# A change to a kernel

A Trainium2 kernel in raw Bass. Each change is traced through the code before it is run; then its result is given, and at the end why.

## The inputs

From the reference program:

~~~python
kernel_name = 'mk_seq_preln_d1_jaxref_r4_938cf9'
~~~

The reference program's inputs, by name, type and shape:

~~~text
L0_attn_hidden_states: float32 [8, 512, 512]
L0_attn_wq_a: float32 [384, 512]
L0_attn_q_norm_w: float32 [384]
L0_attn_wq_b: float32 [3072, 384]
L0_attn_wkv_a: float32 [192, 512]
L0_attn_kv_norm_w: float32 [128]
L0_attn_wkv_b: float32 [4096, 128]
L0_attn_wo: float32 [512, 2048]
L0_ffn_gate_w: float32 [512, 1536]
L0_ffn_up_w: float32 [512, 1536]
L0_ffn_down_w: float32 [1536, 512]
L0_ffn_gate_scale: float32 [1536]
L0_ffn_up_scale: float32 [1536]
L0_ffn_down_scale: float32 [512]
~~~

## The kernel

This version passes the check below. Parts that the changes do not touch are left out, as marked.

~~~python
from contextlib import ExitStack
import concourse.bass as bass
import numpy as np
from concourse import mybir
F32 = mybir.dt.float32
F16 = mybir.dt.float16
F8 = mybir.dt.float8e4
I32 = mybir.dt.int32
U16 = mybir.dt.uint16
ALU = mybir.AluOpType
ACT = mybir.ActivationFunctionType
AX_X = mybir.AxisListType.X
P = 128
B, S, H = 8, 512, 512
NH = 16
# ... lines 16 to 19 left out
NT = S // P
# ... lines 21 to 25 left out
EPS_RMS = 1e-6
XS = 2.0**6
WS = 2.0**8
QS = 2.0**6
# ... lines 30 to 35 left out
EXP_SCALE = float(1.0 / np.sqrt(DQK) / (SQ * KS))
LN_BOOST = float(np.log(PBOOST))
PROJ = 1.0 / (XS * WS)
QDOWN = SQ / (QS * WS)
# ... lines 40 to 48 left out
N_ROT = 2 * NT
N_ROT_FFN = 5
RSQRT_MAGIC = 0x5F3759DF
RSQRT_OPS = 12
RMS_N = RSQRT_OPS + 1
def build(nc, x, w_a, w_pe, w_nope, w_k, w_v, w_o, norm_cols, kv_norm_row, w_ffn,
          gate_scale, up_scale, down_scale, ident_d, cos_d, sin_d, out):
    ctx = ExitStack()
    with ctx:
        def sb(name, shape, dt):
            return ctx.enter_context(nc.sbuf_tensor(name, shape, dt))
        def sem(name):
            return ctx.enter_context(nc.semaphore(name))
# ... lines 62 to 77 left out
        ss = sb("ss", [P, NT, 2], F32)
        rs_v = sb("rs_v", [P, 8], F32)
        rs_y = sb("rs_y", [P, 8], F32)
        rs_t = sb("rs_t", [P, 8], F32)
        rs_x = sb("rs_x", [P, NT], F32)
        rs_s = sb("rs_s", [P, NT, 2], F32)
# ... lines 84 to 90 left out
        def carve(at, dt, *shape):
            size = {F32: 4, F16: 2, F8: 1, U16: 2}[dt]
            n = int(np.prod(shape))
            assert at % 4 == 0 and n * size % 4 == 0 and at + n * size <= ARENA_B, (at, shape)
            v = arena[:, at // 4:(at + n * size) // 4]
            if dt is not F32:
                v = v.bitcast(dt)
            if len(shape) == 1:
                return v
            names = "abcde"[:len(shape)]
            return v.rearrange(f"p ({' '.join(names)}) -> p {' '.join(names)}",
                               **{c: s for c, s in zip(names, shape)})
# ... lines 103 to 150 left out
        XN = carve(o_xn, F32, NT, H)
# ... lines 152 to 154 left out
        assert at[0] <= ARENA_B, at[0]
# ... lines 156 to 168 left out
        f_clip = carve(o_misc + 4 * FC, F16, FC)
        def f_set(c):
            return c % 2 + (2 if c >= NC_HEADS else 0)
        bank = [ctx.enter_context(nc.psum_tensor(f"bank{i}", [P, 512], F32)) for i in range(4, 8)]
        SC = ctx.enter_context(nc.psum_tensor("scores", [P, 4, 512], F32))
        BQ, BC, BO, BT = bank
        OBANK = (BO, BT, BC, BO)
        RBANK = (BO[:, :], BT[:, :])
        SETUP_KBANK = (BQ, BT, BC, BO)
        KBANK = (SC[:, 0], SC[:, 1], BQ, BT)
        QBANK = (BQ, BQ, SC[:, 2], SC[:, 3])
        def any_bank(n):
            return SC[:, n, :] if n < 4 else bank[n - 4][:, :]
        s = {n: sem(n) for n in (
            "ld_id", "ld_const", "ld_a", "ld_pe", "ld_k", "ld_v", "ld_x", "ld_res", "ld_dsc",
            "stored", "turn", "c_id16", "c_cols", "k_scaled", "w_psum", "w_hi", "w_lo",
            "f_a", "f_aw", "f_b", "f_bw", "f_clip", "f_diff", "f_free",
            "ln_chain", "rms_chain", "k_chain",
            "ln1_chain", "x32", "xs", "xt1", "xn", "xtp", "xth", "xtl", "qkv", "ssq", "qn", "kn", "qtp", "ktp", "qth", "qtl",
            "kth", "ktl", "kvh", "kvl", "qsh", "qsl", "qt_t", "kt_t", "kr", "kph", "kpl", "kpp", "ka", "kb",
            "qpp", "rot4", "rot", "qpeh", "qpel",
            "lat", "qap", "qah", "qal", "mxr", "shift",
            "sp", "ex", "ph", "pl", "den", "rden", "ctp", "cth", "ctl", "outp", "outr",
            "gu", "th", "gt", "ft", "fh", "fl", "dn", "yt", "yo",
        )}
        f_ld = [sem(f"f_ld{i}") for i in range(2)]
        q1_t = [sem(f"q1_t{i}") for i in range(2)]
        p_t = [[sem(f"p_t{i}{h}") for h in range(2)] for i in range(2)]
        ld_x0 = [sem(f"ld_x0{t}") for t in range(NT)]
        ld_nope = [sem(f"ld_nope{q}") for q in range(4)]
        ld_o = [sem(f"ld_o{q}") for q in range(4)]
        class Chain:
            def __init__(self, eng, name, base):
                self.eng, self.sem, self.base, self.n = eng, s[name], base, 0
            def add(self, ins):
                self.n += 1
                ins.then_inc(self.sem, 1)
            def wait(self):
                self.eng.wait_ge(self.sem, self.base + self.n)
            def link(self, ins):
                self.add(ins)
                self.wait()
        def tile(t):
            return slice(t * P, (t + 1) * P)
# ... lines 213 to 225 left out
        def rot_buf(a, n):
            if n < N_ROT_FFN:
# ... lines 228 to 239 left out
        def _(sp):
            for t in range(NT):
                sp.dma_start(XN[:, t], x[0, tile(t)]).then_inc(ld_x0[t], 16)
            sp.dma_start(ident[:], ident_d).then_inc(s["ld_id"], 16)
            sp.dma_start(g_a, w_a).then_inc(s["ld_a"], 16)
            sp.dma_start(ncol[:], norm_cols).then_inc(s["ld_const"], 16)
            sp.dma_start(cosT[:], cos_d.rearrange("(t p) d -> p t d", p=P)).then_inc(s["ld_const"], 16)
            sp.dma_start(sinT[:], sin_d.rearrange("(t p) d -> p t d", p=P)).then_inc(s["ld_const"], 16)
            sp.dma_start(gsc[:], gate_scale).then_inc(s["ld_const"], 16)
            sp.dma_start(usc[:], up_scale).then_inc(s["ld_const"], 16)
            sp.dma_start(g_kn, kv_norm_row.broadcast_to((P, KL))).then_inc(s["ld_k"], 16)
            sp.dma_start(g_k, w_k).then_inc(s["ld_k"], 16)
            sp.dma_start(g_pe, w_pe).then_inc(s["ld_pe"], 16)
            for q in range(4):
                sp.dma_start(g_nope[:, 4 * q:4 * q + 4], w_nope[:, 4 * q:4 * q + 4]).then_inc(ld_nope[q], 16)
            sp.dma_start(g_v, w_v).then_inc(s["ld_v"], 16)
# ... lines 256 to 261 left out
            xb = x.rearrange("b (t p) d -> b p t d", p=P)
            ob = out.rearrange("b (t p) d -> b p t d", p=P)
            def rope_rows(i, par):
                if isinstance(i, int):
                    src = QPE[:, i].rearrange("p t d -> p (t d)")
                else:
                    src = QPE.rearrange("p h t d -> p (h t d)")[:, bass.ds(i * (NT * 2 * DR), NT * 2 * DR)]
                sp.sem_inc(s["turn"])
                sp.dma_start_transpose(Q1[:, par, :].rearrange("p (t q) -> p t q", t=NT), src).then_inc(q1_t[par], 16)
            def prob_rows_hi(g, par, half):
                two = slice(2 * half, 2 * half + 2)
                sp.wait_ge(s["ph"], NT * g + 2 * half + 2)
                sp.sem_inc(s["turn"])
                sp.dma_start_transpose(PT[:, par, 0, two].rearrange("p t k q -> p (t k) q"),
                                       PH[:, par, two, :].rearrange("p t k -> p (t k)")).then_inc(p_t[par][half], 16)
            def prob_rows_lo(g, par, half):
                two = slice(2 * half, 2 * half + 2)
                sp.wait_ge(s["pl"], 2 * g + half + 1)
# ... lines 280 to 292 stand in the diff
                    prob_rows_hi(g, par, 0)
                    prob_rows_lo(g, par, 0)
                    prob_rows_hi(g, par, 1)
                    prob_rows_lo(g, par, 1)
            def weight_chunk(c):
# ... lines 298 to 311 stand in the diff
                    two = slice(2 * half, 2 * half + 2)
                    sp.sem_inc(s["turn"])
                    sp.dma_start_transpose(XT1[:, p, two].rearrange("p t k q -> p (t k) q"),
                                           stg[:, p, two, :].rearrange("p t h -> p (t h)")).then_inc(s["xt1"], 16)
            def query_rows(b, half):
                two = slice(2 * half, 2 * half + 2)
                for p, made in enumerate(("qsh", "qsl")):
                    sp.wait_ge(s[made], b * NT + 2 * half + 2)
                    sp.sem_inc(s["turn"])
                    sp.dma_start_transpose(QT[:, p, two].rearrange("p t k q -> p (t k) q"),
                                           QHL[:, p, two, :].rearrange("p t n -> p (t n)")).then_inc(s["qt_t"], 16)
            def key_rows(b):
                sp.wait_ge(s["kvh"], b + 2)
                sp.wait_ge(s["kvl"], b + 2)
                sp.sem_inc(s["turn"])
                sp.dma_start_transpose(KT.rearrange("p a (t q) -> p (a t) q", t=NT),
                                       KV.rearrange("p a t k -> p (a t k)")).then_inc(s["kt_t"], 16)
                sp.wait_ge(s["kph"], b * 2 + 4)
                sp.wait_ge(s["kpl"], b + 2)
                sp.sem_inc(s["turn"])
                sp.dma_start_transpose(KAB.rearrange("p a (t q) -> p (a t) q", t=NT), KPE2).then_inc(s["kt_t"], 16)
            def batch(b, last, first=False):
                base = b * NH
                stg = STG_FIRST if first else STG
# ... lines 336 to 349 stand in the diff
                        for c in chunks_of(i):
                            if c + 2 < NC_HEADS:
                                weight_chunk(c + 2)
                sp.wait_ge(s["ctp"], (b + 1) * N_CT)
                sp.dma_start(DSC, down_scale.rearrange("(a d) -> a d", a=1).broadcast_to((P, H))).then_inc(s["ld_dsc"], 16)
                if first:
                    sp.wait_ge(s["qkv"], 2 * 2 * NT)
                    for c in range(NC_HEADS, NC_HEADS + 4):
                        weight_chunk(c)
                if not last:
                    query_rows(b, 0)
# ... lines 361 to 369 left out
                    sp.wait_ge(s["qpel"], (b + 1) * N_ROT + NT)
                    rope_rows(0, 0)
                    rope_rows(1, 1)
                for t in range(NT):
                    sp.wait_ge(s["yo"], b * NT + t + 1)
                    sp.dma_start(ob[bass.ds(b, 1), :, t].rearrange("a p d -> (a p) d"), XR[:, t]).then_inc(s["stored"], 16)
# ... lines 376 to 381 left out
            sp.dma_start(XR, x[0].rearrange("(t p) d -> p t d", p=P)).then_inc(s["ld_res"], 16)
# ... lines 383 to 387 left out
        def _(pe):
            def absorbed_weights(m):
# ... lines 390 to 392 left out
                if m < 3:
                    pe.wait_ge(s["lat"], 2 * m + 3)
# ... lines 395 to 401 left out
            def output_weights(h):
                if h == 0:
                    pe.wait_ge(s["kb"], 1)
                elif h == 1:
# ... lines 406 to 446 left out
            def rotated(a, n, dst):
                half, t = n // NT, n % NT
                for j in range(NQ):
                    m = mul3(pe, dst, lambda p: QT[:, p, t, j, :],
                             lambda p: WPE[:, p, j, half * 512:(half + 1) * 512], j == 0, j == NQ - 1)
                m.then_inc(s["qpp"], 1)
            def setup_keys_and_rotated():
                key_transposes()
                done = 0
                for n in range(N_ROT_FFN):
# ... lines 457 to 459 left out
                    while done < NH * (n + 1) // N_ROT_FFN:
# ... lines 461 to 465 left out
            def rotated_ahead(a, n):
                if n == 0:
                    pe.wait_ge(s["qt_t"], a * (2 * NT * 8))
                elif n > 1:
                    pe.wait_ge(s["rot4"], a * N_ROT + n - 1)
                rotated(a, n, RBANK[n % 2])
            def absorb(h, g):
# ... lines 473 to 476 left out
                else:
                    w = lambda p, j: WAB[:, p, :, :].rearrange("p h n -> p (h n)")[:, bass.ds(h * QL + j * P, P)]
# ... lines 479 to 481 left out
            def scores(b, pair, par):
# ... lines 483 to 485 left out
                for t in range(NT):
                    if not (isinstance(pair, int) and pair == 0 and par == 0):
                        pe.wait_ge(s["ph"], g * NT + (t - NT + 1))
                    elif isinstance(b, int) and b == 0:
                        pe.wait_ge(s["rot4"], N_ROT_FFN if t == 0 else t + 1)
                    else:
                        pe.wait_ge(s["yt"], b * NT + (t - NT + 1))
                    rows = slice(DR * (t % 2), DR * (t % 2) + DR)
# ... lines 494 to 497 left out
                    mul3(pe, dst, lambda p: QA[:, par, p, tile(t)], lambda p: KT[:, p, :], False, True).then_inc(s["sp"], 1)
            def values(b, pair, par):
# ... lines 500 to 502 left out
                for half in range(2):
                    pe.wait_ge(p_t[par][half], (b * (NH // 2) + pair + 1) * 32)
# ... lines 505 to 510 left out
            def last_values(b, last):
                pe.wait_ge(s["outr"], (b * NH + NH - 1) * NT)
                for half in range(2):
                    pe.wait_ge(p_t[1][half], (b + 1) * (NH // 2) * 32)
                    if half and not last:
                        pe.wait_ge(s["lat"], (b + 1) * (2 * NT) + 2)
                    dst = (BC, BQ)[half]
                    cols, two = slice(2 * half * P, 2 * half * P + 2 * P), slice(2 * half, 2 * half + 2)
                    for j in range(NT):
                        pe.matmul(dst[:, cols], lhsT=KV[:, 0, j, :], rhs=PT[:, 1, 0, two, j, :], start=(j == 0), stop=False)
                        pe.matmul(dst[:, cols], lhsT=KV[:, 1, j, :], rhs=PT[:, 1, 0, two, j, :], start=False, stop=False)
                        m = pe.matmul(dst[:, cols], lhsT=KV[:, 0, j, :], rhs=PT[:, 1, 1, two, j, :], start=False,
                                      stop=(j == NT - 1))
                    m.then_inc(s["ctp"], 1)
            def project_out(b, pair, par):
# ... lines 526 to 528 left out
                else:
                    w = lambda p: WVO[:, p, :, :].rearrange("p h n -> p (h n)")[:, bass.ds(h * H, H)]
# ... lines 531 to 544 left out
            def head_step(b, pair, par, first=False, ahead=True):
# ... lines 546 to 548 left out
                if ahead:
# ... lines 550 to 552 left out
            def attention(b, last, first):
                base = b * NH
# ... lines 555 to 560 left out
                rotated_ahead(b, N_ROT_FFN)
                scores(b, 0, 0)
                absorb(2, base + 2)
                for n in range(N_ROT_FFN + 1, N_ROT):
# ... lines 565 to 572 left out
                lat = (b + 1) * (2 * NT)
                if not last:
                    pe.wait_ge(s["xt1"], (b + 1) * 64)
                    pe.wait_ge(s["qal"], base + NH)
# ... lines 577 to 580 left out
                if not last:
                    pe.wait_ge(s["lat"], lat + 1)
                    latent("q", 1)
                project_out(b, final, 0)
                ph = (base + NH - 1) * NT
# ... lines 586 to 590 left out
                if not last:
# ... lines 592 to 595 left out
                    pe.wait_ge(s["lat"], lat + 2)
# ... lines 597 to 601 left out
            def ffn(b, last, first):
# ... lines 603 to 606 left out
                for t in range(NT):
                    if not last:
                        pe.wait_ge(s["lat"], (b + 1) * (2 * NT) + (3, 4, 5, 7)[t])
# ... lines 610 to 646 left out
                for c in range(1, NF):
# ... lines 648 to 650 left out
                    if not last:
                        if CHUNK_ROT <= c < CHUNK_ROT + N_ROT_FFN:
# ... lines 653 to 663 left out
            pe.wait_ge(s["ld_id"], 16)
            for t in range(NT):
                x_transposes(0, t, XN)
# ... lines 667 to 677 left out
            pe.wait_ge(s["ld_v"], 16)
# ... lines 679 to 684 left out
        def _(act):
            def absorbed_hi(m):
                act.wait_ge(s["w_psum"], m + 1)
                _, _, src, dst, scale = ab_step(m)
# ... lines 689 to 712 left out
            def latent(a, i, setup=False):
# ... lines 714 to 717 left out
                if not (setup and i == 0):
                    act.wait_ge(s["ssq"], a * (2 * NT) + i)
                col = 0 if which == "q" else 1
                act.activation(JUNK[:, 0:n], src[:, 0:n], ACT.Square, scale=float(PROJ / np.sqrt(n)),
                               accum_out=ss[:, t, col:col + 1]).then_inc(s["ssq"], 1)
                act.activation(raw, src[:, 0:QL if which == "q" else KL + DR], ACT.Copy).then_inc(s["lat"], 1)
# ... lines 724 to 726 left out
            def kv_hi(a):
                for t in range(NT):
                    m = act.activation(KV[:, 0, t, :], KN[:, t, :], ACT.Copy, scale=rs_s[:, t, 1:2])
                m.then_inc(s["kvh"], 1)
            def queries_hi(a, t):
                if t == 0:
                    act.wait_ge(s["rms_chain"], (a + 1) * RMS_N)
                act.activation(QHL[:, 0, t, :], QN[:, t, :], ACT.Copy, scale=rs_s[:, t, 0:1]).then_inc(s["qsh"], 1)
            def kpe_hi(a):
                act.wait_ge(s["kr"], a + 1)
                for half in range(2):
                    act.activation(KPN[:, :, half * DR:(half + 1) * DR], KR, ACT.Copy).then_inc(s["kph"], 1)
            def q_hi(t, src):
                act.wait_ge(s["qtp"], t + 1)
                act.activation(QT[:, 0, t], src[:, 0:QL].rearrange("p (k n) -> p k n", k=NQ), ACT.Copy,
                               scale=QS).then_inc(s["qth"], 1)
# ... lines 743 to 747 left out
            def rot_hi(a, n):
                half, t = n // NT, n % NT
                act.wait_ge(s["rot"], a * 2 * N_ROT + 2 * n + 2)
                act.activation(QPE[:, half * 8:half * 8 + 8, t, DR * (t % 2):DR * (t % 2) + DR],
                               rot_buf(a, n).rearrange("p (h d) -> p h d", h=NH // 2), ACT.Copy).then_inc(s["qpeh"], 1)
            def setup_rotated():
                done = 0
                for n in range(N_ROT_FFN):
                    while done < NH * (n + 1) // N_ROT_FFN:
# ... lines 757 to 774 left out
            def head_step(i, base, par, first=False, ahead=True, chunks=()):
                g = base + i
# ... lines 777 to 779 left out
                if ahead:
# ... lines 781 to 783 left out
            def attention(b, last, first):
                base = b * NH
                if not first:
                    act.wait_ge(s["yo"], b * NT)
                probs(base, 0, True)
                qa_hi(base + 2, 0)
                rot_hi(b, N_ROT_FFN)
                probs(base + 1, 1, False)
                for n in range(N_ROT_FFN + 1, N_ROT):
# ... lines 793 to 796 left out
                qa_hi(base + 3, 1)
                if first:
                    for i in range(2, NH - 2):
                        head_step(i, base, i % 2, chunks=chunks_of(i))
                else:
                    with act.Fori(1, NH // 2 - 1) as pair:
                        i = pair * 2
                        head_step(i, base, 0)
                        head_step(i + 1, base, 1)
                for k in range(2):
                    i = NH - 2 + k
                    head_step(i, base, k, ahead=False, chunks=chunks_of(i) if first else ())
# ... lines 809 to 813 left out
            def ffn(b, last, first):
# ... lines 815 to 819 left out
                    act.wait_ge(s["ft"], b * NF + c + 1)
                    if c >= 4:
                        act.wait_ge(s["dn"], b * (NF - 1 + NT) + c - 3)
                    act.activation(FU[:, c % 4, 0, :], FT[:, c % 2, :], ACT.Copy).then_inc(s["fh"], 1)
                for c in range(NF):
                    n = c - 1 - CHUNK_ROT
                    tanh(c)
                    if not last:
                        if 0 <= n < N_ROT_FFN:
                            rot_hi(b + 1, n)
                    fused_hi(c)
# ... lines 831 to 840 stand in the diff
                if not last:
                    qa_hi((b + 1) * NH, 0)
                    qa_hi((b + 1) * NH + 1, 1)
            def batch(b, last, first=False):
                attention(b, last, first)
                x_hi(b + 1)
                ffn(b, last, first)
            act.wait_ge(s["ld_a"], 16)
            for k in range(N_A):
                act.activation(WA[:, 0, k, :], g_a[:, k, :], ACT.Copy, scale=WS).then_inc(s["w_hi"], 1)
            x_hi(0)
            act.wait_ge(s["ld_pe"], 16)
# ... lines 853 to 873 left out
        def _(dve):
            def split_lo(dst, src, scale, hi):
                return dve.scalar_tensor_tensor(out=dst, in0=src, scalar=scale, in1=hi, op0=ALU.mult, op1=ALU.subtract)
# ... lines 877 to 884 left out
                dve.tensor_scalar(f_a8[q], f_ring[q], 240.0, -240.0, ALU.min, ALU.max,
                                  saturate=False).then_inc(s["f_a"], 1)
            def join_chunk(c):
                k = c % 2
                dve.wait_ge(s["f_bw"], c + 1)
                if c >= 1:
                    dve.wait_ge(s["f_free"], c)
                dve.tensor_scalar(f_clip, f_b16[k], 240.0, -240.0, ALU.min, ALU.max).then_inc(s["f_clip"], 1)
                dve.wait_ge(s["f_clip"], c + 1)
                dve.tensor_tensor(f_clip, f_b16[k], f_clip, ALU.subtract).then_inc(s["f_diff"], 1)
                dve.wait_ge(s["f_diff"], c + 1)
# ... lines 896 to 913 stand in the diff
                ch = Chain(dve, "ln_chain", 0)
                for t in range(NT):
                    dve.wait_ge(ld_x0[t], 16)
                    ch.add(dve.bn_stats(bn[:, t, :], XN[:, t, :]))
                ch.wait()
                ch.add(dve.memset(rs_t[:, 0:NT], 0.0))
                for t in range(NT):
                    ch.add(dve.bn_aggr(mv[:, t, :], bn[:, t, :]))
                ch.wait()
                rsqrt(ch, mv[:, :, 1], NT, EPS_LN)
                assert ch.n == LN_N
            def layer_norm(dst, src, u):
                for t in range(NT):
                    dve.tensor_scalar(dst[:, t, :], src[:, t, :], mv[:, t, 0:1], rs_y[:, t:t + 1], ALU.subtract,
                                      ALU.mult).then_inc(s["xn"], 1)
            def x_lo(u):
                for t in range(NT):
                    dve.wait_ge(s["xth"], u * NT + t + 1)
                    split_lo(XT[:, 1, :, tile(t)], SC[:, t, :].rearrange("p (k n) -> p k n", k=NK), XS,
                             XT[:, 0, :, tile(t)]).then_inc(s["xtl"], 1)
            LN1_N = 22
            def next_norm(b, part):
                done = (0, 2, 4, 9, 15)[part]
                ch = Chain(dve, "ln1_chain", b * LN1_N + done)
                ve, y, t = rs_v[:, 0:NT], rs_y[:, 0:NT], rs_t[:, 0:NT]
                def newton():
                    ch.link(dve.tensor_tensor(t, y, y, ALU.mult))
# ... lines 941 to 947 stand in the diff
                elif part == 2:
                    ch.add(dve.memset(rs_t[:, 0:NT], 0.0))
                    for k in range(NT):
                        ch.add(dve.bn_aggr(mv[:, k, :], bn[:, k, :]))
                    ch.wait()
                elif part == 3:
                    ch.link(dve.tensor_scalar(ve, mv[:, :, 1], EPS_LN, None, ALU.add))
                    ch.link(dve.tensor_scalar(t.bitcast(I32), ve.bitcast(I32), 1, None, ALU.logical_shift_right))
                    ch.link(dve.tensor_scalar(y.bitcast(I32), t.bitcast(I32), -1.0, float(RSQRT_MAGIC), ALU.mult, ALU.add))
                    newton()
                else:
                    newton()
# ... lines 960 to 973 stand in the diff
                                          ALU.mult)
                m.then_inc(s["kn"], 1)
            def q_norm():
                for t in range(NT):
                    dve.tensor_scalar(QN[:, t, :], QN[:, t, :], rs_y[:, 2 * t:2 * t + 1], PROJ, ALU.mult,
                                      ALU.mult).then_inc(s["qn"], 1)
            def keys_lo_setup():
                dve.wait_ge(s["kvh"], 1)
                split_lo(KV[:, 1], KN, KS, KV[:, 0]).then_inc(s["kvl"], 1)
            def keys_lo(a):
                dve.wait_ge(s["kvh"], a + 1)
                for t in range(NT):
                    m = split_lo(KV[:, 1, t, :], KN[:, t, :], rs_s[:, t, 1:2], KV[:, 0, t, :])
                m.then_inc(s["kvl"], 1)
            def queries_lo(a, t):
                dve.wait_ge(s["qsh"], (a - 1) * NT + t + 1)
                split_lo(QHL[:, 1, t, :], QN[:, t, :], rs_s[:, t, 0:1], QHL[:, 0, t, :]).then_inc(s["qsl"], 1)
            def q_lo(t, src):
                dve.wait_ge(s["qth"], t + 1)
                split_lo(QT[:, 1, t], src[:, 0:QL].rearrange("p (k n) -> p k n", k=NQ), QS,
                         QT[:, 0, t]).then_inc(s["qtl"], 1)
            def rot_products(a, n, src):
                t = n % NT
                dve.wait_ge(s["qpp"], a * N_ROT + n + 1)
                if n >= 2:
                    dve.wait_ge(s["rot"], a * 2 * N_ROT + 2 * n - 2)
                pair = src.rearrange("p (h d two) -> p h d two", d=HR, two=2)
                for m, tab in enumerate((cosT, sinT)):
                    r = dve.tensor_tensor(
                        TRG[:, n % 2, m].rearrange("p (h d two) -> p h d two", d=HR, two=2), pair,
                        tab[:, t, :].unsqueeze(1).unsqueeze(3).broadcast_to((P, NH // 2, HR, 2)), ALU.mult)
                r.then_inc(s["rot4"], 1)
            def rot_lo(a, n):
                half, t = n // NT, n % NT
                heads = slice(half * 8, half * 8 + 8)
                dve.wait_ge(s["qpeh"], a * N_ROT + n + 1)
                hi, lo = (slice(DR * o, DR * o + DR) for o in (t % 2, 1 - t % 2))
# ... lines 1011 to 1017 left out
            def setup_rotated():
                done = 0
                for n in range(N_ROT_FFN):
                    rot_products(0, n, SC[:, n % NT, :])
                    if n >= 1:
                        rot_lo(0, n - 1)
                    while done < NH * (n + 1) // N_ROT_FFN:
# ... lines 1025 to 1027 left out
                rot_lo(0, N_ROT_FFN - 1)
# ... lines 1029 to 1032 left out
            def maxima(g):
                for t in range(NT):
                    dve.wait_ge(s["sp"], NT * g + t + 1)
                    dve.tensor_reduce(mx[:, t:t + 1], SC[:, t, :], AX_X, ALU.max).then_inc(s["mxr"], 1)
                    dve.wait_ge(s["mxr"], NT * g + t + 1)
                    dve.tensor_scalar(shift[:, t:t + 1], mx[:, t:t + 1], -EXP_SCALE, LN_BOOST, ALU.mult,
                                      ALU.add).then_inc(s["shift"], 1)
            def sums_of_head(g, par):
                dve.wait_ge(s["ex"], NT * g + NT)
                dve.tensor_scalar(dsum[:], esum[:, par, :], KS * VS * CS, None, ALU.mult).then_inc(s["den"], 1)
                dve.wait_ge(s["den"], g + 1)
                dve.reciprocal(rden[:], dsum[:]).then_inc(s["rden"], 1)
            def context(n, cols, src=BC):
                dve.wait_ge(s["ctp"], n + 1)
                dve.tensor_scalar(CT[:, 0, cols], src[:, cols], CS, None, ALU.mult).then_inc(s["cth"], 1)
                dve.wait_ge(s["cth"], n + 1)
                split_lo(CT[:, 1, cols], src[:, cols], CS, CT[:, 0, cols]).then_inc(s["ctl"], 1)
            def add_out(g, t):
                if t == 0:
                    dve.wait_ge(s["rden"], g + 1)
                dve.wait_ge(s["outp"], g * NT + t + 1)
                dve.scalar_tensor_tensor(out=XR[:, t, :], in0=OBANK[t][:, :], scalar=rden[:, t:t + 1],
                                         in1=XR[:, t, :], op0=ALU.mult, op1=ALU.add).then_inc(s["outr"], 1)
            def head_step(i, b, par, ahead=True, chunks=(), part=None):
                g, n = b * NH + i, b * N_CT + i
# ... lines 1058 to 1063 stand in the diff
                context(n - 1, slice(0, S))
                if i == 1:
                    dve.wait_ge(s["ld_res"], b * NH + 16)
                for t in range(NT):
                    add_out(g - 1, t)
                if ahead:
                    qa_lo(g + 2, par)
                if part in (2, 3):
                    next_norm(b, part + 1)
                for c in chunks:
# ... lines 1074 to 1085 stand in the diff
                start = 3
                for i in range(2, NH):
                    part = i - start if 0 <= i - start < 4 and not last else None
                    head_step(i, b, i % 2, ahead=i < NH - 2, chunks=chunks_of(i) if first else (), part=part)
            def last_of_attention(b):
                g, u = b * NH + NH - 1, b + 1
                sums_of_head(g, 1)
                for half in range(2):
                    context(b * N_CT + NH - 1 + half, slice(2 * half * P, 2 * half * P + 2 * P), (BC, BQ)[half])
                ch = Chain(dve, "ln_chain", u * LN_N)
                for t in range(NT):
                    add_out(g, t)
# ... lines 1098 to 1100 left out
                ch.add(dve.memset(rs_t[:, 0:NT], 0.0))
# ... lines 1102 to 1104 left out
                rsqrt(ch, mv[:, :, 1], NT, EPS_LN)
                assert ch.n == LN_N
                dve.wait_ge(s["pl"], (b + 1) * 2 * NH)
                layer_norm(XN2, XR, u)
            def ffn(b, last, first):
                def tile_step(c):
                    n, par = b * NF + c, c % 2
                    dve.wait_ge(s["th"], n + 1)
                    dve.scalar_tensor_tensor(out=GT[:, par, :], in0=TH[:, par, :], scalar=1.0, in1=GBANK(c)[:, :],
                                             op0=ALU.add, op1=ALU.mult).then_inc(s["gt"], 1)
                    dve.wait_ge(s["gt"], n + 1)
                    dve.wait_ge(s["gu"], 2 * n + 2)
                    if c >= 2:
                        dve.wait_ge(s["fl"], n - 1)
                    dve.scalar_tensor_tensor(out=FT[:, par, :], in0=UBANK(c)[:, :], scalar=usc[:, c:c + 1],
                                             in1=GT[:, par, :], op0=ALU.mult, op1=ALU.mult).then_inc(s["ft"], 1)
                for c in range(NF):
                    tile_step(c)
# ... lines 1123 to 1134 stand in the diff
                    if 0 <= n < N_ROT_FFN:
                        rot_products(b + 1, n, RBANK[n % 2])
                    if first and NC_HEADS + c < NC_FF:
                        round_chunk(NC_HEADS + c)
                    if first and NC_HEADS < NC_HEADS + c <= NC_FF:
                        join_chunk(NC_HEADS + c - 1)
                if not last:
                    qa_lo((b + 1) * NH, 0)
                dve.wait_ge(s["ld_dsc"], b * 16 + 16)
                for t in range(NT):
                    dve.wait_ge(s["dn"], b * (NF - 1 + NT) + NF - 1 + t + 1)
                    dve.scalar_tensor_tensor(out=YT[:, t], in0=SC[:, t, :], scalar=1.0 / FS, in1=DSC, op0=ALU.mult,
                                             op1=ALU.mult).then_inc(s["yt"], 1)
# ... lines 1148 to 1155 left out
            layer_norm(XN, XN, 0)
# ... lines 1157 to 1159 left out
            dve.wait_ge(s["ld_id"], 16)
            dve.tensor_copy(ident16[:], ident[:]).then_inc(s["c_id16"], 1)
            dve.wait_ge(s["ld_const"], 16 * 5)
            cc = Chain(dve, "c_cols", 0)
            cc.add(dve.tensor_scalar(ncol[:, 0:NQ], ncol[:, 0:NQ], WS, None, ALU.mult))
            cc.add(dve.tensor_scalar(ncol[:, NQ:NQ + 1], ncol[:, NQ:NQ + 1], VS, None, ALU.mult))
            cc.add(dve.scalar_tensor_tensor(out=usc[:], in0=usc[:], scalar=FS / (2 * XS * XS), in1=gsc[:],
                                            op0=ALU.mult, op1=ALU.mult))
            cc.wait()
            cc.link(dve.tensor_scalar(gsc[:], gsc[:], 0.5 / XS, None, ALU.mult))
            for j in range(N_PE):
                weights_lo(N_A + j, g_pe[:, j, :], lambda p, j=j: WPE[:, p, j, :], ncol[:, j:j + 1])
            latents_norm(0)
# ... lines 1173 to 1188 left out
        def _(pool):
            def rotate(a, n):
                pool.wait_ge(s["rot4"], a * N_ROT + n + 1)
                if n >= 2:
                    pool.wait_ge(s["qpel"], a * N_ROT + n - 1)
                rq = rot_buf(a, n).rearrange("p (n two) -> p n two", two=2)
                by_cos, by_sin = (TRG[:, n % 2, m].rearrange("p (n two) -> p n two", two=2) for m in range(2))
                pool.tensor_tensor(rq[:, :, 0], by_cos[:, :, 0], by_sin[:, :, 1], ALU.subtract).then_inc(s["rot"], 1)
                pool.tensor_tensor(rq[:, :, 1], by_sin[:, :, 0], by_cos[:, :, 1], ALU.add).then_inc(s["rot"], 1)
            def keys_rotate(a):
                pool.wait_ge(s["lat"], (a + 1) * 2 * NT)
                kc = Chain(pool, "k_chain", a * 6)
                pair = KPE.rearrange("p t (d two) -> p t d two", two=2)
                prod = [KTR[:, n].rearrange("p (t d) -> p t d", t=NT) for n in range(4)]
                for n, (e, tab) in enumerate(((0, cosT), (1, sinT), (0, sinT), (1, cosT))):
                    kc.add(pool.tensor_tensor(prod[n], pair[:, :, :, e], tab[:], ALU.mult))
                kc.wait()
                rk = KR.rearrange("p t (d two) -> p t d two", two=2)
# ... lines 1207 to 1210 left out
            def keys_rotated_lo(a):
                pool.wait_ge(s["kph"], a * 2 + 2)
                twice = lambda v: v.unsqueeze(2).broadcast_to((P, NT, 2, DR))
                pool.tensor_tensor(KPL.rearrange("p t (two d) -> p t two d", two=2), twice(KR), twice(KPN[:, :, 0:DR]),
                                   ALU.subtract).then_inc(s["kpl"], 1)
            def head(g, par):
                for half in range(2):
                    two = slice(2 * half, 2 * half + 2)
                    pool.wait_ge(s["ex"], NT * g + 2 * half + 2)
                    pool.wait_ge(s["ph"], NT * g + 2 * half + 2)
                    pool.tensor_tensor(PL[:, par, two, :], P32[:, two, :], PH[:, par, two, :],
                                       ALU.subtract).then_inc(s["pl"], 1)
            def next_norm(b, t, stg):
                n = b * 2 * NT + 2 * t
                if t == 0:
                    pool.wait_ge(s["ln1_chain"], (b + 1) * 22)
                    pool.sem_inc(s["turn"])
                pool.tensor_scalar(XN[:, t, :], XN[:, t, :], mv[:, t, 0:1], rs_x[:, t:t + 1], ALU.subtract,
                                   ALU.mult).then_inc(s["x32"], 1)
                pool.wait_ge(s["x32"], b * NT + t + 1)
                pool.sem_inc(s["turn"])
                pool.tensor_copy(stg[:, 0, t, :], XN[:, t, :]).then_inc(s["xs"], 1)
                pool.wait_ge(s["xs"], n + 1)
# ... lines 1234 to 1246 stand in the diff
            def ffn(b, last):
                if not last:
                    keys_rotate(b + 1)
                for c in range(NF):
                    n = c - CHUNK_ROT
                    if c == 2 and not last:
                        keys_rotated_lo(b + 1)
                    pool.wait_ge(s["fh"], b * NF + c + 1)
                    pool.tensor_tensor(FU[:, c % 4, 1, :], FT[:, c % 2, :], FU[:, c % 4, 0, :],
                                       ALU.subtract).then_inc(s["fl"], 1)
                    if 0 <= n < N_ROT_FFN and not last:
                        rotate(b + 1, n)
# ... lines 1259 to 1264 left out
            pool.wait_ge(s["ld_k"], 32)
            pool.tensor_tensor(g_k, g_k, g_kn.unsqueeze(1).broadcast_to((P, NH, KL)), ALU.mult).then_inc(s["k_scaled"], 1)
            pool.wait_ge(s["ld_const"], 16 * 5)
            keys_rotate(0)
            keys_rotated_lo(0)
            for n in range(N_ROT_FFN):
                rotate(0, n)
# ... lines 1272 to 1283 left out
def kernel(**inputs):
# ... lines 1285 to 1288 left out
    def add(name, a):
        a = np.ascontiguousarray(a)
        arrays[name] = a
        args.append(nc.dram_tensor(name, a.shape, mybir.dt.from_np(a.dtype), kind="ExternalInput").ap())
    def rows(a):
        return a.reshape(-1, P, a.shape[-1]).transpose(1, 0, 2)
    w = {n.split("_", 2)[2]: np.asarray(a) for n, a in inputs.items()}
# ... lines 1296 to 1317 left out
~~~

## The check

Each version is built for the chip and then run in the instruction-level simulator with its race detector on. The run must end, and the outputs must be finite and agree with the reference within bounds. A version can fail by a data race, a semaphore race, a deadlock, NaN or inf, wrong values, a read of memory that it has not written, or a refusal by the build. The simulator fills memory that was never written with NaN and refuses most reads of bytes that still belong to an earlier tile.

## Change 1, to the kernel above

~~~diff
--- before.py
+++ after.py
@@ -280,13 +280,15 @@
                 sp.sem_inc(s["turn"])
                 sp.dma_start_transpose(PT[:, par, 1, two].rearrange("p t k q -> p (t k) q"),
                                        PL[:, par, two, :].rearrange("p t k -> p (t k)")).then_inc(p_t[par][half], 16)
-            def head(i, base, par, ahead=True):
+            def head(i, base, par, ahead=True, between=None):
                 g = base + i
                 if ahead:
                     sp.wait_ge(s["sp"], NT * g + NT)
                     rope_rows(i + 2, par)
                     prob_rows_hi(g, par, 0)
                     prob_rows_hi(g, par, 1)
+                    if between:
+                        between()
                     prob_rows_lo(g, par, 0)
                     prob_rows_lo(g, par, 1)
                 else:
@@ -298,14 +300,13 @@
                 sp.wait_ge(s["f_a"], c - 1)
                 sp.wait_ge(s["f_b"], c - 1)
                 sp.dma_start(f_ring[f_set(c)], w_ffn[:, c * FC:(c + 1) * FC]).then_inc(f_ld[c % 2], 16)
-            def next_input(b):
+            def next_input(b, half):
+                two = slice(2 * half, 2 * half + 2)
                 sp.wait_ge(s["qkv"], (b + 1) * 2 * NT)
                 if isinstance(b, int) and b == 0:
                     sp.wait_ge(s["qpel"], N_ROT)
-                for half in range(2):
-                    two = slice(2 * half, 2 * half + 2)
-                    sp.dma_start(XN[:, two], xb[bass.ds(b + 1, 1), :, two].rearrange("a p t d -> (a p) t d")).then_inc(
-                        s["ld_x"], 16)
+                sp.dma_start(XN[:, two], xb[bass.ds(b + 1, 1), :, two].rearrange("a p t d -> (a p) t d")).then_inc(
+                    s["ld_x"], 16)
             def turn_input(b, p, stg):
                 sp.wait_ge(s["xs"], (b + 1) * 2 * NT)
                 for half in range(2):
@@ -336,14 +337,15 @@
                 for i in range(NH):
                     if i == 6:
                         sp.wait_ge(s["qpel"], (b + 1) * N_ROT)
+                    between = None
                     if i == 1:
                         sp.wait_ge(s["rot"], (b + 1) * 2 * N_ROT)
-                    head(i, base, i % 2, ahead=i < NH - 2)
+                    if i in (2, 3) and not last:
+                        between = lambda: next_input(b, i - 2)
+                    head(i, base, i % 2, ahead=i < NH - 2, between=between)
                     if i == 0 and not first:
                         sp.wait_ge(s["stored"], b * (16 * NT))
                         sp.dma_start(XR, xb[bass.ds(b, 1)].rearrange("a p t d -> (a p) t d")).then_inc(s["ld_res"], 16)
-                    if i == 1 and not last:
-                        next_input(b)
                     if i in (11, 12) and not last:
                         turn_input(b, i - 11, stg)
                     if first:
@@ -831,10 +833,10 @@
                     if not last:
                         if c == 0:
                             kpe_hi(b + 1)
-                        if c in (1, 2):
-                            queries_hi(b + 1, 2 * c - 2)
-                            queries_hi(b + 1, 2 * c - 1)
-                        if c == 3:
+                        if c in (2, 3):
+                            queries_hi(b + 1, 2 * c - 4)
+                            queries_hi(b + 1, 2 * c - 3)
+                        if c == 4:
                             kv_hi(b + 1)
                     if first and NC_HEADS + c < NC_FF:
                         round_chunk(NC_HEADS + c)
@@ -896,18 +898,24 @@
                 dve.wait_ge(s["f_aw"], c + 1)
                 w = WFF[:, c * FC:(c + 1) * FC]
                 dve.tensor_tensor(w, w, f_clip, ALU.add).then_inc(s["f_free"], 1)
-            def rsqrt(ch, v, n, eps):
+            def rsqrt(ch, v, n, eps, ops=range(RSQRT_OPS)):
                 ve, y, t = rs_v[:, 0:n], rs_y[:, 0:n], rs_t[:, 0:n]
-                if len(v.shape) == 3:
-                    ve, y, t = (q.rearrange("p (a b) -> p a b", a=v.shape[1]) for q in (ve, y, t))
-                ch.link(dve.tensor_scalar(ve, v, eps, None, ALU.add))
-                ve, y, t = rs_v[:, 0:n], rs_y[:, 0:n], rs_t[:, 0:n]
-                ch.link(dve.tensor_scalar(t.bitcast(I32), ve.bitcast(I32), 1, None, ALU.logical_shift_right))
-                ch.link(dve.tensor_scalar(y.bitcast(I32), t.bitcast(I32), -1.0, float(RSQRT_MAGIC), ALU.mult, ALU.add))
-                for _ in range(3):
-                    ch.link(dve.tensor_tensor(t, y, y, ALU.mult))
-                    ch.link(dve.scalar_tensor_tensor(out=t, in0=t, scalar=-0.5, in1=ve, op0=ALU.mult, op1=ALU.mult))
-                    ch.link(dve.scalar_tensor_tensor(out=y, in0=t, scalar=1.5, in1=y, op0=ALU.add, op1=ALU.mult))
+                for k in ops:
+                    if k == 0 and len(v.shape) == 3:
+                        ch.link(dve.tensor_scalar(ve.rearrange("p (a b) -> p a b", a=v.shape[1]), v, eps, None, ALU.add))
+                    elif k == 0:
+                        ch.link(dve.tensor_scalar(ve, v, eps, None, ALU.add))
+                    elif k == 1:
+                        ch.link(dve.tensor_scalar(t.bitcast(I32), ve.bitcast(I32), 1, None, ALU.logical_shift_right))
+                    elif k == 2:
+                        ch.link(dve.tensor_scalar(y.bitcast(I32), t.bitcast(I32), -1.0, float(RSQRT_MAGIC), ALU.mult,
+                                                  ALU.add))
+                    elif k % 3 == 0:
+                        ch.link(dve.tensor_tensor(t, y, y, ALU.mult))
+                    elif k % 3 == 1:
+                        ch.link(dve.scalar_tensor_tensor(out=t, in0=t, scalar=-0.5, in1=ve, op0=ALU.mult, op1=ALU.mult))
+                    else:
+                        ch.link(dve.scalar_tensor_tensor(out=y, in0=t, scalar=1.5, in1=y, op0=ALU.add, op1=ALU.mult))
             LN_N = 9 + RSQRT_OPS
             assert LN_N == 21
             def setup_stats():
@@ -941,7 +949,7 @@
                     ch.link(dve.scalar_tensor_tensor(out=t, in0=t, scalar=-0.5, in1=ve, op0=ALU.mult, op1=ALU.mult))
                     ch.link(dve.scalar_tensor_tensor(out=y, in0=t, scalar=1.5, in1=y, op0=ALU.add, op1=ALU.mult))
                 if part < 2:
-                    dve.wait_ge(s["ld_x"], b * 32 + 32)
+                    dve.wait_ge(s["ld_x"], b * 32 + 16 * part + 16)
                     for k in (2 * part, 2 * part + 1):
                         ch.add(dve.bn_stats(bn[:, k, :], XN[:, k, :]))
                     ch.wait()
@@ -960,14 +968,17 @@
                     newton()
                     ch.link(dve.tensor_scalar(rs_x[:], y, XS, None, ALU.mult))
                 assert done + ch.n == (2, 4, 9, 15, 22)[part]
-            def latents_norm(a):
-                dve.wait_ge(s["ssq"], (a + 1) * 2 * NT)
-                ch = Chain(dve, "rms_chain", a * RMS_N)
-                rsqrt(ch, ss[:, :, :], 2 * NT, EPS_RMS)
-                ch.link(dve.tensor_scalar(rs_s[:, :, :], rs_y[:, :].rearrange("p (t c) -> p t c", c=2), QS * PROJ, None,
-                                          ALU.mult))
-                assert ch.n == RMS_N
-                dve.wait_ge(s["lat"], (a + 1) * 2 * NT)
+            def latents_norm(a, part=None):
+                first, end = (0, RSQRT_OPS) if part is None else ((0, 4), (4, 8), (8, RSQRT_OPS))[part]
+                if first == 0:
+                    dve.wait_ge(s["ssq"], (a + 1) * 2 * NT)
+                ch = Chain(dve, "rms_chain", a * RMS_N + first)
+                rsqrt(ch, ss[:, :, :], 2 * NT, EPS_RMS, range(first, end))
+                if end == RSQRT_OPS:
+                    ch.link(dve.tensor_scalar(rs_s[:, :, :], rs_y[:, :].rearrange("p (t c) -> p t c", c=2), QS * PROJ,
+                                              None, ALU.mult))
+                    assert first + ch.n == RMS_N
+                    dve.wait_ge(s["lat"], (a + 1) * 2 * NT)
             def keys_norm():
                 for t in range(NT):
                     m = dve.tensor_scalar(KN[:, t, :], KN[:, t, :], rs_y[:, 2 * t + 1:2 * t + 2], PROJ, ALU.mult,
@@ -1058,6 +1069,8 @@
                 for c in chunks:
                     round_chunk(c)
                 maxima(g)
+                if i == 1:
+                    rot_products(b, N_ROT - 1, RBANK[(N_ROT - 1) % 2])
                 sums_of_head(g - 1, 1 - par)
                 if part in (0, 1, 2):
                     next_norm(b, part)
@@ -1074,12 +1087,11 @@
                     join_chunk(c)
             def attention(b, last, first):
                 base = b * NH
+                maxima(base)
                 rot_products(b, N_ROT_FFN, RBANK[N_ROT_FFN % 2])
-                maxima(base)
                 qa_lo(base + 2, 0)
                 rot_products(b, N_ROT_FFN + 1, RBANK[(N_ROT_FFN + 1) % 2])
                 rot_lo(b, N_ROT_FFN)
-                rot_products(b, N_ROT_FFN + 2, RBANK[N_ROT_FFN % 2])
                 head_step(1, b, 1, chunks=chunks_of(1) if first else ())
                 for n in range(N_ROT_FFN + 1, N_ROT):
                     rot_lo(b, n)
@@ -1123,12 +1135,12 @@
                     if last:
                         continue
                     n = c - CHUNK_ROT
-                    if c == 0:
-                        latents_norm(b + 1)
-                    if c in (2, 3):
-                        queries_lo(b + 1, 2 * c - 4)
-                        queries_lo(b + 1, 2 * c - 3)
-                    if c == 4:
+                    if c < 3:
+                        latents_norm(b + 1, c)
+                    if c in (3, 4):
+                        queries_lo(b + 1, 2 * c - 6)
+                        queries_lo(b + 1, 2 * c - 5)
+                    if c == 5:
                         keys_lo(b + 1)
                     if 1 <= n <= N_ROT_FFN:
                         rot_lo(b + 1, n - 1)
@@ -1234,13 +1246,12 @@
                 pool.tensor_tensor(stg[:, 1, t, :], XN[:, t, :], stg[:, 0, t, :], ALU.subtract).then_inc(s["xs"], 1)
             def attention(b, last, first):
                 base = b * NH
-                rotate(b, N_ROT_FFN)
                 start = 7
                 stg = STG_FIRST if first else STG
                 for i in range(NH):
                     head(base + i, i % 2)
                     if i == 0:
-                        for n in range(N_ROT_FFN + 1, N_ROT):
+                        for n in range(N_ROT_FFN, N_ROT):
                             rotate(b, n)
                     if 0 <= i - start < NT and not last:
                         next_norm(b, i - start, stg)
~~~

### Trace

1. Hunks in order.
 - SP `head` gains `between`, called after the two `prob_rows_hi`.
 - `next_input(b, half)` issues one DMA into half of `XN`, incrementing `ld_x`. It moves from after head 1 to inside heads 2 and 3.
 - ACT `queries_hi` moves to c = 2, 3 and `kv_hi` to c = 4.
 - DVE `rsqrt` takes an `ops` range.
 - DVE `next_norm` parts 0 and 1 wait on `ld_x` at `b*32 + 16*part + 16`.
 - `latents_norm` is cut in three (`rms_chain`).
 - `rot_products(b, 7)` moves into `head_step(1)` after `maxima`; `maxima(base)` moves first.
 - DVE FFN: norm parts at c = 0, 1, 2, `queries_lo` at c = 3, 4, `keys_lo` at c = 5.
 - Pool `rotate(b, 5)` moves behind `head(base, 0)`.

2. Closure. `between = lambda: next_input(b, i - 2)` captures `i` late. Is it called with a changed `i`? It is called inside the same trip's `head(...)`, so i = 2 gives half 0 and i = 3 gives half 1. `ahead=i < NH - 2` is true for both, so both calls happen. `b` may be a loop register; the slice `bass.ds(b + 1, 1)` is unchanged.

3. What must be finished before `XN` is overwritten? `sp.wait_ge(s["qkv"], (b + 1) * 2 * NT)` is still in `next_input`, and the b = 0 wait on `qpel` at N_ROT = 8 too. For the latter, DVE's `rot_lo(b, 7)` comes right after `head_step(1)`. Could SP, waiting inside head 2, block something that step needs? Before that point SP has issued rope rows 4 and the hi transposes of head 2. DVE `head_step(1)` and `rot_lo` 6 and 7 need only PE, ACT and Pool work, plus head 0's context, whose transposes were issued at SP i = 0. No cycle is visible.

4. The new `ld_x` threshold. Before, both DMAs were issued together and DVE waited for `b * 32 + 32`, their total. Now part 0 waits for `b * 32 + 16` and then reads `XN[:, 0]` and `XN[:, 1]` by `bn_stats`; part 1 waits for 32. Two DMAs add 16 each to one semaphore. Can the second DMA be in flight when the first wait is evaluated, with the first not landed?
 - For b = 0, DMA 0 is issued at SP head 2 and DMA 1 at SP head 3.
 - Between them on SP stand `prob_rows_lo(2,...)` (waits on `pl`), `sp.wait_ge(s["sp"], NT*g + NT)` with g = 3 (16), `rope_rows(5, 1)`, and two `prob_rows_hi(3,...)` waiting on `ph` 14 and 16.
 - No printed line there waits on `ld_x`, so SP itself never confirms that DMA 0 landed.

5. Does another engine give that order indirectly? The first wait for DMA 0 is in DVE `next_norm(b, 0)`. With `start = 3`, part 0 falls in `head_step(3)`. Its order is `maxima(g)`, `sums_of_head(g - 1, ...)`, then `if part in (0, 1, 2): next_norm(b, part)`. SP's gate for DMA 1 is `ph` of head 3, from ACT, which depends on `shift` of head 3. That is made by `maxima(3)`, earlier in DVE order than the wait. So `ph` 16 can be reached while DVE is still before or at the `ld_x >= 16` wait. Nothing makes DMA 1's issue follow that wait. `sp`, `ph` and `pl` come from PE, ACT and Pool, none of which needs `ld_x` by then; Pool's `next_norm` starts at i = 7.

6. What do the increments then mean? The Trainium skill's DMA page says a completion is up to 16 separate +1 writes, that DMAs on one issuing engine do not complete in FIFO order, and that with two DMAs in flight on one semaphore a wait for the first's 16 can be met partly by the second's. With, say, 12 from DMA 0 and 4 from DMA 1, the value is 16 while part of `XN[:, 0:2]` is old. The wait can be met by different increments, and `bn_stats` would also read bytes DMA 0 still writes. Same issuing queue does not close it. Part 1 at 32 is the full sum and is sound. Across batches the base is sound too, since part 1 of the previous batch consumed the total.

7. Correction check: does the other multi-DMA use suffer likewise? `p_t[par][half]` is waited at 32 per head, `xt1` at 64, `ld_const` at 80: all totals. `ld_x0[t]` and `ld_nope[q]` use a semaphore per piece. Only `ld_x` now has an intermediate threshold.

8. DVE rotation reorder, b = 0. `maxima(0)` needs `scores(0,0)`; PE's printed waits there are `rot4` 5 and `t + 1`, met in setup. `rot_products(5)` waits `qpp` 6 and `rot` 8. `rot_products(6)` waits `rot` 10. `rot_lo(5)` waits `qpeh` 6, so ACT `rot_hi(5)` at `rot` 12, so Pool `rotate(5)`, now behind Pool `head(0)`, which needs `ex` and `ph` of head 0; these follow `maxima(0)`. No cycle.
 `rot_products(7)` waits `rot` 12, already met, so TRG slot 1 is free. ACT `rot_hi(7)` needs `rot` 16: `rot4` 8 and `qpel` 6 precede, and DVE's `qa_lo(3)` comes after `rot_products(7)`. It closes in the printed lines.

9. BT: `rotated(7)` lies in RBANK[1] = BT, also OBANK[1]. Head 0's projection needs `context(0)`, issued after `rot_products(7)` in `head_step(1)`. PE lines 565-572 are left out, so other uses of BT cannot be shown.

10. `rsqrt` split. Ops 0-3, 4-7, 8-11: k = 3, 6, 9 square, k = 4, 7, 10 scale, k = 5, 8, 11 finish, three Newton rounds as before. Chain bases 0, 4, 8 with the link gives 12 + 1 = RMS_N 13. `rs_v`, `rs_y` and `rs_t` are not touched by `tile_step`. For `ve` a 2-D slice is rearranged only for k = 0; operands are the same.

11. FFN shifts. ACT `queries_hi(a, 0)` at c = 2 waits `rms_chain` (a + 1)*13, finished by DVE at c = 2 after `tile_step(2)`, whose `th` and `ft` ACT has already passed. `queries_lo` at c = 3 needs `qsh` from c = 2, and `keys_lo` at c = 5 needs `kvh` from c = 4. CHUNK_ROT and PE's FFN lines are left out, so the distance to PE's `qt_t` wait cannot be counted.

12. Weighing. The moved rotations and the split chain close; the `ld_x` wait at `b * 32 + 16` does not, since DMA 1 may be issued before that wait passes and no line orders it after DMA 0's completion. The race detector is expected to meet this in the first batch, head 3, and report the semaphore before any stale data shows. A data race on `XN` would be its consequence. The forecast is a semaphore race.

Verdict before the run: it fails with a semaphore race (chance of passing: 17 in 100).

### Result

The version failed with a semaphore race.

~~~text
SemaphoreRace: SP (I-155) increments semaphore 106:ld_x from 16 to 32 and is not ordered after DVE (I-6782)'s wait for it >= 16, which can be met by SP (I-134) (incremented it to 16) and also by this update: on hardware the wait may pass after either.
~~~

## Trying a fix

Steps 4 to 6 found this fault: I-134 is the half 0 DMA, I-155 the half 1 DMA, and I-6782 the wait at 16 in `next_norm` part 0. Each half needs a separate completion count. An SP wait between them would also order them, but would hold up the queue.

~~~diff
--- before.py
+++ after.py
@@ -181,5 +181,5 @@
             return SC[:, n, :] if n < 4 else bank[n - 4][:, :]
         s = {n: sem(n) for n in (
-            "ld_id", "ld_const", "ld_a", "ld_pe", "ld_k", "ld_v", "ld_x", "ld_res", "ld_dsc",
+            "ld_id", "ld_const", "ld_a", "ld_pe", "ld_k", "ld_v", "ld_x", "ld_x1", "ld_res", "ld_dsc",
             "stored", "turn", "c_id16", "c_cols", "k_scaled", "w_psum", "w_hi", "w_lo",
             "f_a", "f_aw", "f_b", "f_bw", "f_clip", "f_diff", "f_free",
@@ -307,5 +307,5 @@
                     sp.wait_ge(s["qpel"], N_ROT)
                 sp.dma_start(XN[:, two], xb[bass.ds(b + 1, 1), :, two].rearrange("a p t d -> (a p) t d")).then_inc(
-                    s["ld_x"], 16)
+                    s[("ld_x", "ld_x1")[half]], 16)
             def turn_input(b, p, stg):
                 sp.wait_ge(s["xs"], (b + 1) * 2 * NT)
@@ -950,5 +950,5 @@
                     ch.link(dve.scalar_tensor_tensor(out=y, in0=t, scalar=1.5, in1=y, op0=ALU.add, op1=ALU.mult))
                 if part < 2:
-                    dve.wait_ge(s["ld_x"], b * 32 + 16 * part + 16)
+                    dve.wait_ge(s[("ld_x", "ld_x1")[part]], b * 16 + 16)
                     for k in (2 * part, 2 * part + 1):
                         ch.add(dve.bn_stats(bn[:, k, :], XN[:, k, :]))
~~~

Each semaphore now receives 16 per batch, so the wait at `b * 16 + 16` counts only the DMA whose half `bn_stats` reads. The next batch's load of that half follows `qkv`, which depends on this norm. One more semaphore is taken, likely within the limit. The main risk is a second fault hidden so far: the later `queries_lo` against PE's left-out FFN waits, or the moved rotations. A pass is the likelier outcome. Chance of passing: 77 in 100.

The patched version passed the check.

The run confirms that counting each half apart removes the race and that no second fault hid behind it in the simulator; the patched version was not run on a chip. The patch cures the fault: only half 0's DMA can now meet part 0's wait. It gives up one more semaphore and no overlap, and both DMAs may still be in flight together. The forecast's risk about PE's FFN waits was a guess at left-out lines.

## Why change 1 failed

The deciding rule is that an increment which a wait did not count, and which could stand in for one that it counted, is safe only when it is ordered after the wait, or after the increments that the wait counted. The second DMA's increment was ordered after neither. Before the change the threshold was `b * 32 + 32`, the sum of both DMAs, so neither could stand in for the other.

A chip could be harmed too. The Trainium skill's page "DMA: Bandwidth & Descriptors" reports stale reads on trn2 when two DMAs in flight share one semaphore. `bn_stats` could then read old `XN` rows (not run).

The trace in hindsight. The forecast was right. Steps 4 to 6 decided it and hold: the intermediate threshold, no `ld_x` dependence before SP issues the second DMA, and mixed completions. Step 4's list of what stands on SP between the two DMAs leaves out the first batch's `weight_chunk` call with its waits on `f_a` and `f_b`; the message shows that these do not order the second DMA either. Step 3's "need only" is too narrow: DVE's `head_step(1)` also waits on `ld_res`, whose DMA SP issues before head 1, and in the first batch it takes the weight chunks that SP loads. The first result does not settle step 9, which rested on left-out PE lines, nor step 11's uncounted distance to PE's `qt_t` wait. The patched version leaves both pieces of code as they were and passed the check, so no race or deadlock was found there in the simulator.

To carry over. When a wait for the total of several DMAs on one semaphore is split into intermediate thresholds, check that each later DMA is issued only after the earlier wait has passed or the earlier DMA has completed; otherwise wait for the total, or give each DMA in flight its own semaphore.
